# A change to a kernel

A Trainium2 kernel in Tile for eight cores. Each change is traced through the code before it is run; then its result is given, and at the end why.

## The inputs

From the reference program:

~~~python
kernel_name = 'mk_flamingo_gated_d1_seqx_r8_827809'
~~~

The reference program's inputs, by name, type and shape, before any split over the cores:

~~~text
x: bfloat16 [16, 256, 128]
ctx_1024: bfloat16 [16, 1601, 128]
g_xattn: bfloat16 [1]
g_ffn: bfloat16 [1]
L0_xattn_ln_g: bfloat16 [128]
L0_xattn_ln_b: bfloat16 [128]
L0_xattn_cln_g: bfloat16 [128]
L0_xattn_cln_b: bfloat16 [128]
L0_xattn_Wq: bfloat16 [128, 1024]
L0_xattn_Wkv: bfloat16 [128, 128]
L0_xattn_Wo: bfloat16 [1024, 128]
L0_xattn_Wff1: bfloat16 [128, 1024]
L0_xattn_Wff2: bfloat16 [512, 128]
L0_ffn_router_w: bfloat16 [8, 128]
L0_ffn_w1: bfloat16 [8, 128, 512]
L0_ffn_w2: bfloat16 [8, 512, 128]
~~~

## The kernel

This version passes the check below.

~~~python
from collections import deque
import concourse.bass as bass
import concourse.tile as tile
from concourse import mybir
from concourse.masks import make_identity
BF = mybir.dt.bfloat16
F32 = mybir.dt.float32
I32 = mybir.dt.int32
U32 = mybir.dt.uint32
AF = mybir.ActivationFunctionType
OP = mybir.AluOpType
AX = mybir.AxisListType
ET = mybir.EngineType
EPS = 1e-5
def input_shard_spec():
    c = ("core_a", "core_b", "hbm")
    return {"x": (c, None, None), "ctx_1024": (c, None, None)}
def kernel(tc, ins, outs):
    nc = tc.nc
    out = outs[0]
    V, A, G, PE = nc.vector, nc.scalar, nc.gpsimd, nc.tensor
    x, ctx = ins["x"], ins["ctx_1024"]
    with (
        tc.sbuf_pool(name="const", bufs=1) as cp,
        tc.sbuf_pool(name="work", bufs=2) as wp,
        tc.sbuf_pool(name="ptile", bufs=4) as ptp,
        tc.psum_pool(name="ps_s", bufs=2) as ps_s,
        tc.psum_pool(name="ps_o", bufs=2) as ps_o,
        tc.psum_pool(name="ps_m", bufs=2) as ps_m,
        tc.manual_schedule(engines={ET.PE, ET.Activation, ET.DVE, ET.Pool}),
    ):
        xs = cp.tile([128, 2, 2, 128], BF, name="xs")
        cx = cp.tile([128, 2, 12, 128], BF, name="cx")
        cxt = cp.tile([128, 128], BF, name="cxt")
        cxl = cp.tile([2, 128], BF, name="cxl")
        wq = cp.tile([128, 1024], BF, name="wq")
        wkk = cp.tile([128, 128], BF, name="wkk")
        wk2 = cp.tile([128, 128], BF, name="wk2")
        wo = cp.tile([128, 8, 128], BF, name="wo")
        wf1 = cp.tile([128, 1024], BF, name="wf1")
        wf2 = cp.tile([128, 4, 128], BF, name="wf2")
        rw = cp.tile([8, 128], BF, name="rw")
        w1 = cp.tile([128, 8, 512], BF, name="w1")
        w2 = cp.tile([128, 8, 4, 128], BF, name="w2")
        cvec = cp.tile([128, 4], BF, name="cvec")
        ident = cp.tile([128, 128], BF, name="ident")
        gg = cp.tile([128, 2], BF, name="gg")
        def cmain(b):
            return ctx[b, 0:1536, :].rearrange("(p t) d -> p t d", t=12)
        make_identity(nc, ident[:])
        nc.sync.dma_start(out=xs[:, 0], in_=x[0].rearrange("(p j) d -> p j d", j=2))
        nc.sync.dma_start(out=cx[:, 0, 0:4], in_=cmain(0)[:, 0:4])
        for i, n in enumerate(("ln_g", "ln_b", "cln_g", "cln_b")):
            nc.scalar.dma_start(out=cvec[:, i : i + 1], in_=ins["L0_xattn_" + n][:].rearrange("(p o) -> p o", o=1))
        nc.sync.dma_start(out=wkk[:, 0:128], in_=ins["L0_xattn_Wkv"][:, :])
        nc.sync.dma_start(out=wq[:], in_=ins["L0_xattn_Wq"][:, :])
        nc.sync.dma_start(out=cx[:, 0, 4:12], in_=cmain(0)[:, 4:12])
        for b in range(2):
            nc.sync.dma_start(out=cxt[b * 64 : (b + 1) * 64, :], in_=ctx[b, 1536:1600, :])
        nc.sync.dma_start(out=cxl[:], in_=ctx[:, 1600, :])
        nc.sync.dma_start(out=xs[:, 1], in_=x[1].rearrange("(p j) d -> p j d", j=2))
        nc.sync.dma_start(out=cx[:, 1], in_=cmain(1))
        G.dma_start(out=gg[:, 0:1], in_=ins["g_xattn"][:].partition_broadcast(128))
        G.dma_start(out=gg[:, 1:2], in_=ins["g_ffn"][:].partition_broadcast(128))
        nc.sync.dma_start(out=rw[:], in_=ins["L0_ffn_router_w"][:, :])
        nc.sync.dma_start(out=wf1[:], in_=ins["L0_xattn_Wff1"][:, :])
        nc.sync.dma_start(out=wo[:], in_=ins["L0_xattn_Wo"][:, :].rearrange("(c p) d -> p c d", p=128))
        nc.sync.dma_start(out=wf2[:], in_=ins["L0_xattn_Wff2"][:, :].rearrange("(c p) d -> p c d", p=128))
        nc.sync.dma_start(out=w1[:], in_=ins["L0_ffn_w1"][:, :, :].rearrange("e d h -> d e h"))
        for e in range(8):
            nc.sync.dma_start(out=w2[:, e], in_=ins["L0_ffn_w2"][e].rearrange("(c p) d -> p c d", p=128))
        cv32 = cp.tile([128, 4], F32, name="cv32")
        tg = cp.tile([128, 2], F32, name="tg")
        qT = cp.tile([128, 2, 2, 8, 128], BF, name="qT")
        kT = [cp.tile([128, 1536], BF, name=f"kT{b}") for b in range(2)]
        ktt = [cp.tile([128, 64], BF, name=f"ktt{b}") for b in range(2)]
        ktl = [cp.tile([128, 2], BF, name=f"ktl{b}") for b in range(2)]
        va = [cp.tile([128, 12, 65], BF, name=f"va{b}") for b in range(2)]
        vt = [cp.tile([128, 65], BF, name=f"vt{b}") for b in range(2)]
        vl = [cp.tile([128, 65], F32, name=f"vl{b}") for b in range(2)]
        iota = cp.tile([128, 8], F32, name="iota")
        half_neg = cp.tile([128, 1], F32, name="half_neg")
        G.memset(half_neg[:], -0.5)
        for b in range(2):
            G.memset(va[b][:, :, 64:65], 1.0)
            G.memset(vt[b][:, 64:65], 1.0)
            G.memset(vl[b][:, 64:65], 1.0)
            G.memset(ktl[b][:], 0.0)
        for e in range(8):
            G.memset(iota[:, e : e + 1], float(e))
        def ln_stats(srcs, np_=128, eps=EPS, between=None, pool=False, st=None):
            T = len(srcs)
            given = st is not None
            if not given:
                st = wp.tile([128, T, 6], F32, name="ln_st", tag=f"ln_st{T}")
            mv = wp.tile([128, T, 2], F32, name="ln_mv", tag=f"ln_mv{T}", bufs=4)
            rs = wp.tile([128, T], F32, name="ln_rs", tag=f"ln_rs{T}", bufs=4)
            for t, src in enumerate(srcs):
                if not given:
                    V.bn_stats(st[:np_, t], src)
            if between:
                between()
            for t in range(T):
                V.bn_aggr(mv[:np_, t], st[:np_, t])
            vv = wp.tile([128, T], F32, name="ln_vv", tag=f"ln_vv{T}")
            V.tensor_scalar_add(vv[:np_], mv[:np_, :, 1], eps)
            G.tensor_tensor(out=rs[:np_], in0=vv[:np_], in1=half_neg[:np_].to_broadcast([np_, T]), op=OP.pow)
            if not pool:
                return mv, rs
            nm = wp.tile([128, T], F32, name="ln_nm", tag=f"ln_nm{T}")
            V.tensor_scalar(out=nm[:], in0=mv[:, :, 0], scalar1=-1.0, scalar2=None, op0=OP.mult)
            return mv, rs, nm
        def ln_out(z, src, st, t, np_=128):
            mv, rs = st[0], st[1]
            V.tensor_scalar(out=z, in0=src, scalar1=mv[:np_, t, 0:1], scalar2=rs[:np_, t : t + 1], op0=OP.subtract, op1=OP.mult)
        def ln_out_pool(zs, srcs, st, t0):
            mv, rs, nm = st
            for t, (z, src) in enumerate(zip(zs, srcs)):
                G.tensor_scalar(out=z, in0=src, scalar1=nm[:, t0 + t : t0 + t + 1], scalar2=rs[:, t0 + t : t0 + t + 1], op0=OP.add, op1=OP.mult)
        def affine(eng, dst, src, k):
            if eng is A:
                A.activation(out=dst, in_=src, func=AF.Identity, scale=cv32[:, k : k + 1], bias=cv32[:, k + 1 : k + 2])
            else:
                V.tensor_scalar(out=dst, in0=src, scalar1=cv32[:, k : k + 1], scalar2=cv32[:, k + 1 : k + 2], op0=OP.mult, op1=OP.add)
        def copy(eng, dst, src):
            if eng is A:
                A.activation(out=dst, in_=src, func=AF.Copy)
            else:
                V.tensor_copy(dst, src)
        stats = {}
        xnT = cp.tile([128, 2, 2, 128], BF, name="xnT")
        zx = [cp.tile([128, 2, 128], BF, name=f"zx{b}") for b in range(2)]
        zc = [cp.tile([128, 12, 128], BF, name=f"zc{b}") for b in range(2)]
        cnT = [cp.tile([128, 1536], BF, name=f"cnT{b}") for b in range(2)]
        mpool, opool, spool = (ps_m, "m"), (ps_o, "o"), (ps_s, "s")
        def psum(p, shape, dt, name):
            return p[0].tile(shape, dt, name=name, tag=p[1])
        def x_tr(b, j, eng=V):
            pt = ps_m.tile([128, 128], BF, name="pt", tag="m")
            PE.transpose(pt[:], zx[b][:, j], ident[:])
            affine(eng, xnT[:, b, j], pt[:], 0)
        def scaled(eng, dst, src):
            if eng is A:
                A.activation(out=dst, in_=src, func=AF.Copy, scale=0.125)
            else:
                V.tensor_scalar(out=dst, in0=src, scalar1=0.125, scalar2=None, op0=OP.mult)
        def q_proj(b, j, c, engs=(V,), p=mpool):
            n = 4 // len(engs)
            for k, eng in enumerate(engs):
                pq = psum(p, [128, n, 128], F32, "pq")
                for i in range(n):
                    cc = 4 * c + k * n + i
                    PE.matmul(pq[:, i], lhsT=wq[:, cc * 128 : (cc + 1) * 128], rhs=xnT[:, b, j], start=True, stop=True)
                scaled(eng, qT[:, b, j, 4 * c + k * n : 4 * c + (k + 1) * n], pq[:])
        def kv_tr(b, t0, T, eng=V, p=mpool):
            pt = psum(p, [128, 4, 128], BF, "pt4")
            for t in range(T):
                PE.transpose(pt[:, t], zc[b][:, t0 + t], ident[:])
            affine(eng, cnT[b][:, t0 * 128 : (t0 + T) * 128], pt[:, 0:T].rearrange("p j t -> p (j t)"), 2)
        def k_mm(b, t0, T, eng=V, p=mpool):
            pk = psum(p, [128, 512], F32, "pk")
            PE.matmul(pk[:, 0 : T * 128], lhsT=wk2[:], rhs=cnT[b][:, t0 * 128 : (t0 + T) * 128], start=True, stop=True)
            copy(eng, kT[b][:, t0 * 128 : (t0 + T) * 128], pk[:, 0 : T * 128])
        def v_mm(b, t0, T, eng=V, p=mpool):
            pv = psum(p, [128, 4, 64], F32, "pv")
            for t in range(T):
                PE.matmul(pv[:, t], lhsT=cnT[b][:, (t0 + t) * 128 : (t0 + t + 1) * 128], rhs=wkk[:, 64:128], start=True, stop=True)
            copy(eng, va[b][:, t0 : t0 + T, 0:64], pv[:, 0:T])
        zt = cp.tile([128, 128], BF, name="zt")
        zl = cp.tile([2, 128], BF, name="zl")
        cnt = cp.tile([128, 2, 128], BF, name="cnt")
        cnl = cp.tile([128, 2, 128], BF, name="cnl")
        def tail_ln():
            stats["t"] = ln_stats([cxt[:]])
            stats["l"] = ln_stats([cxl[:]], 2)
        def tail_out():
            ln_out(zt[:], cxt[:], stats["t"], 0)
            ln_out(zl[:], cxl[:], stats["l"], 0, 2)
        def tail_tr():
            pt = ps_m.tile([128, 130], BF, name="ptt", tag="m")
            PE.transpose(pt[:, 0:128], zt[:], ident[:])
            PE.transpose(pt[:, 128:130], zl[:], ident[0:2, 0:2])
            for b in range(2):
                affine(V, cnt[:, b, 0:64], pt[:, b * 64 : (b + 1) * 64], 2)
                affine(V, cnl[:, b, 0:1], pt[:, 128 + b : 129 + b], 2)
                G.tensor_copy(cnt[:, b, 64:128], cnt[:, b, 0:64])
                G.tensor_copy(cnl[:, b, 1:128], cnl[:, b, 0:1].to_broadcast([128, 127]))
        def tail_mm(b):
            pk = ps_m.tile([128, 256], F32, name="pkt", tag="m")
            PE.matmul(pk[:, 0:64], lhsT=wk2[:], rhs=cnt[:, b, 0:64], start=True, stop=True)
            PE.matmul(pk[:, 64:65], lhsT=wk2[:], rhs=cnl[:, b, 0:1], start=True, stop=True)
            PE.matmul(pk[:, 128:192], lhsT=cnt[:, b, :], rhs=wkk[:, 64:128], start=True, stop=True)
            PE.matmul(pk[:, 192:256], lhsT=cnl[:, b, :], rhs=wkk[:, 64:128], start=True, stop=True)
            V.tensor_copy(ktt[b][:], pk[:, 0:64])
            V.tensor_copy(ktl[b][0:64, 0:1], pk[0:64, 64:65])
            V.tensor_copy(ktl[b][64:128, 1:2], pk[64:128, 64:65])
            V.tensor_copy(vt[b][:, 0:64], pk[:, 128:192])
            V.tensor_copy(vl[b][:, 0:64], pk[:, 192:256])
        oi = [cp.tile([128, 16, 65], F32, name=f"oi{i}") for i in range(2)]
        base = [cp.tile([128, 16, 65], F32, name=f"base{i}") for i in range(2)]
        on = [cp.tile([128, 16, 64], BF, name=f"on{q}") for q in range(4)]
        plast = [cp.tile([128, 16], F32, name=f"pl{q}") for q in range(4)]
        rec = cp.tile([128, 4, 16, 1], F32, name="rec")
        def qcols(q, c, half):
            return qT[64 * half : 64 * half + 64, q // 2, q % 2, 4 * c : 4 * c + 4, :].rearrange("p h t -> p (h t)")
        def heads(t, c, half):
            return t[:, 8 * c + half : 8 * c + half + 7 : 2]
        def p_last(q):
            ps = ps_m.tile([128, 16], F32, name="psl", tag="m")
            for h in range(8):
                PE.matmul(ps[:, 2 * h : 2 * h + 2], lhsT=qT[:, q // 2, q % 2, h, :], rhs=ktl[q // 2][:], start=True, stop=True)
            src = ps[:]
            if shift["on"]:
                tmp = wp.tile([128, 16], F32, name="pltmp")
                V.tensor_add(tmp[:], ps[:], nmb[q][:])
                src = tmp[:]
            A.activation(out=plast[q][:], in_=src, func=AF.Exp)
            bc = plast[q][:].rearrange("p (h o) -> p h o", o=1).to_broadcast([128, 16, 65])
            G.tensor_mul(base[q % 2][:], bc, vl[q // 2][:].rearrange("p (o d) -> p o d", o=1).to_broadcast([128, 16, 65]))
        def finish_heads(q, c, os_, extra=None):
            tmp = [wp.tile([128, 4, 65], F32, name="otmp", bufs=4) for _ in range(2)]
            for half in range(2):
                V.tensor_add(tmp[half][:], heads(oi[q % 2], c, half), os_[half][:])
            for half in range(2):
                r = heads(rec[:, q], c, half)
                V.reciprocal(r, tmp[half][:, :, 64:65])
                eng = V if q == 3 and c == 1 and half == 0 else G
                eng.tensor_mul(heads(on[q], c, half), tmp[half][:, :, 0:64], r.to_broadcast([128, 4, 64]))
        shift = {"on": False}
        nmb = [cp.tile([128, 16], BF, name=f"nmb{q}") for q in range(4)]
        nrow = cp.tile([1, 4, 16, 128], BF, name="nrow")
        ones = cp.tile([128, 128], BF, name="ones")
        G.memset(ones[:], 1.0)
        def score(dst, lhsT, q, c, half):
            on_ = shift["on"]
            PE.matmul(dst, lhsT=lhsT, rhs=qcols(q, c, half), start=True, stop=not on_)
            if on_:
                n = dst.shape[0]
                PE.matmul(dst.rearrange("p (h t) -> p h t", h=4), lhsT=ones[0:1, 0:n], rhs=heads(nrow[:, q], c, half), start=False, stop=True)
        def row_max(q):
            b, j = q // 2, q % 2
            nm = wp.tile([128, 16], F32, name="nm16")
            for h in range(16):
                r = slice(64 * (h % 2), 64 * (h % 2) + 64)
                lhsT = qT[r, b, j, h // 2, :]
                m2 = wp.tile([128, 2], F32, name="m2")
                s = [ps_s.tile([128, 1024], F32, name="s", tag="s") for _ in range(2)]
                for t in range(3):
                    PE.matmul(s[t // 2][:, (t % 2) * 512 : (t % 2) * 512 + 512], lhsT=lhsT, rhs=kT[b][r, t * 512 : (t + 1) * 512], start=True, stop=True)
                PE.matmul(s[1][:, 512:576], lhsT=lhsT, rhs=ktt[b][r, :], start=True, stop=True)
                PE.matmul(s[1][:, 576:577], lhsT=lhsT, rhs=ktl[b][r, h % 2 : h % 2 + 1], start=True, stop=True)
                V.tensor_reduce(out=m2[:, 0:1], in_=s[0][:], axis=AX.X, op=OP.max)
                V.tensor_reduce(out=m2[:, 1:2], in_=s[1][:, 0:577], axis=AX.X, op=OP.max)
                V.tensor_reduce(out=nm[:, h : h + 1], in_=m2[:], axis=AX.X, op=OP.max)
            V.tensor_scalar(out=nmb[q][:], in0=nm[:], scalar1=-1.0, scalar2=None, op0=OP.mult)
            pt = ps_m.tile([16, 128], BF, name="ptn", tag="m")
            PE.transpose(pt[:], nmb[q][:], ident[:])
            nt = wp.tile([16, 128], BF, name="nt")
            V.tensor_copy(nt[:], pt[:])
            nc.sync.dma_start(out=nrow[:, q].rearrange("o h t -> o (h t)"), in_=nt[:])
        class Tail:
            def __init__(self, q):
                self.q = q
            def qk(self, s):
                kt = ktt[self.q // 2]
                for c in range(2):
                    for half in range(2):
                        score(s[64 * c : 64 * c + 64, half * 512 : (half + 1) * 512], kt[64 * half : 64 * half + 64, :], self.q, c, half)
            def pv(self, p):
                self.part(p, 0)
                return lambda: self.part(p, 1)
            def part(self, p, c):
                q = self.q
                os_ = [ps_m.tile([128, 4, 65], F32, name="om", tag="m") for _ in range(2)]
                r = slice(64 * c, 64 * c + 64)
                for half in range(2):
                    for i in range(4):
                        k = half * 4 + i
                        PE.matmul(os_[half][:, i], lhsT=p[r, k * 128 : (k + 1) * 128], rhs=vt[q // 2][r, :], start=i == 0, stop=True, skip_group_check=True)
                if q == 0 and c == 0:
                    finish_heads(q, c, os_)
                else:
                    for half in range(2):
                        V.tensor_add(heads(oi[q % 2], c, half), heads(base[q % 2], c, half), os_[half][:])
        class Main:
            def __init__(self, q, c, t, os_):
                self.q, self.c, self.t, self.os = q, c, t, os_
            def qk(self, s):
                b = self.q // 2
                for half in range(2):
                    score(s[:, half * 512 : (half + 1) * 512], kT[b][64 * half : 64 * half + 64, self.t * 128 : (self.t + 1) * 128], self.q, self.c, half)
            def pv(self, p):
                q, c, t = self.q, self.c, self.t
                if t == 0:
                    self.os.extend(ps_o.tile([128, 4, 65], F32, name="o", tag="o") for _ in range(2))
                for half in range(2):
                    o = self.os[half]
                    for i in range(4):
                        k = half * 4 + i
                        PE.matmul(o[:, i], lhsT=p[:, k * 128 : (k + 1) * 128], rhs=va[q // 2][:, t], start=t == 0 and i == 0, stop=t == 11, skip_group_check=True)
                if t == 11:
                    if q == 0 and c == 0:
                        for half in range(2):
                            V.tensor_copy(heads(oi[0], c, half), self.os[half][:])
                    else:
                        finish_heads(q, c, self.os)
        def quarter(q):
            steps = []
            for c in range(2):
                os_ = []
                steps += [Main(q, c, t, os_) for t in range(12)]
            steps.insert(20 if q == 0 else 6, Tail(q))
            return steps
        table = {}
        def at(i, fn):
            table.setdefault(i, []).append(fn)
        def run_attention(steps):
            ps = []
            n = len(steps)
            rest = None
            for i in range(n + 2):
                if i < n:
                    s = ps_s.tile([128, 1024], F32, name="s", tag="s")
                    steps[i].qk(s)
                    p = ptp.tile([128, 1024], BF, name="p", tag="p")
                    A.activation(out=p[:], in_=s[:], func=AF.Exp)
                    ps.append(p)
                if rest:
                    rest()
                rest = steps[i - 2].pv(ps[i - 2]) if i >= 2 else None
                for fn in table.pop(i, ()):
                    fn()
            assert not table
        aT = cp.tile([128, 4, 512], BF, name="aT")
        fg = [cp.tile([128, 512], F32, name=f"fg{c}") for c in range(2)]
        fh = [cp.tile([128, 512], F32, name=f"fh{c}") for c in range(2)]
        ft = [cp.tile([128, 512], F32, name=f"ft{c}") for c in range(2)]
        def ff_mm(c):
            ph = ps_m.tile([128, 512], F32, name="ph", tag="m")
            PE.matmul(ph[:], lhsT=wf1[:, c * 128 : (c + 1) * 128], rhs=xnT[:].rearrange("p b j t -> p (b j t)"), start=True, stop=True)
            return ph
        def ff_gate(c):
            ph = ff_mm(4 + c)
            V.tensor_copy(fg[c % 2][:], ph[:])
            A.activation(out=ft[c % 2][:], in_=fg[c % 2][:], func=AF.Tanh, scale=0.5)
        def ff_h(c):
            ph = ff_mm(c)
            V.tensor_mul(fh[c % 2][:], ph[:], fg[c % 2][:])
        def ff_act(c):
            G.tensor_scalar(out=ft[c % 2][:], in0=ft[c % 2][:], scalar1=0.5, scalar2=0.5, op0=OP.mult, op1=OP.add)
            G.tensor_mul(aT[:, c], ft[c % 2][:], fh[c % 2][:])
        x2 = cp.tile([128, 4, 128], F32, name="x2")
        zT = cp.tile([128, 4, 128], BF, name="zT")
        cw = cp.tile([128, 4, 8], F32, name="cw")
        wr = cp.tile([128, 8], BF, name="wr")
        oT = [cp.tile([128, 8, 128], BF, name=f"oT{q}") for q in range(2)]
        z2 = [cp.tile([128, 128], BF, name=f"z2{q}") for q in range(2)]
        def consts2():
            prw = ps_m.tile([128, 8], BF, name="prw", tag="m")
            PE.transpose(prw[:], rw[:], ident[0:8, 0:8])
            V.tensor_copy(wr[:], prw[:])
            A.activation(out=tg[:], in_=gg[:], func=AF.Tanh)
        def o_tr(q, g):
            pt = ps_m.tile([128, 4, 128], BF, name="pto", tag="m")
            for i in range(4):
                c = g * 4 + i
                PE.transpose(pt[:, i], on[q][:, 2 * c : 2 * c + 2, :].rearrange("p h d -> p (h d)"), ident[:])
            V.tensor_copy(oT[q % 2][:, g * 4 : (g + 1) * 4], pt[:])
        def o_proj(q):
            po = ps_m.tile([128, 128], F32, name="po", tag="m")
            for c in range(4):
                PE.matmul(po[:], lhsT=aT[:, c, q * 128 : (q + 1) * 128], rhs=wf2[:, c], start=c == 0, stop=False)
            for c in range(8):
                PE.matmul(po[:], lhsT=oT[q % 2][:, c], rhs=wo[:, c], start=False, stop=c == 7)
            V.scalar_tensor_tensor(out=x2[:, q], in0=po[:], scalar=tg[:, 0:1], in1=xs[:, q // 2, q % 2], op0=OP.mult, op1=OP.add)
        def x2_ln(q):
            stats[q] = ln_stats([x2[:, q]])
        def x2_out(q):
            ln_out(z2[q % 2][:], x2[:, q], stats[q], 0)
        def z_tr(q):
            pt = ps_m.tile([128, 128], BF, name="ptz", tag="m")
            PE.transpose(pt[:], z2[q % 2][:], ident[:])
            V.tensor_copy(zT[:, q], pt[:])
        rt = {}
        def router_a(q):
            pr = ps_m.tile([128, 8], F32, name="pr", tag="m")
            lg = wp.tile([128, 8], F32, name="lg")
            mx = wp.tile([128, 8], F32, name="mx")
            ix = wp.tile([128, 8], U32, name="ix")
            fx = wp.tile([128, 8], F32, name="fx")
            e = wp.tile([128, 8], F32, name="re")
            t = wp.tile([128, 8], F32, name="rt")
            k = wp.tile([128, 8], F32, name="rk")
            sm = wp.tile([128, 4], F32, name="rsm")
            rt[q] = (lg, fx, e, t, k, sm)
            PE.matmul(pr[:], lhsT=zT[:, q], rhs=wr[:], start=True, stop=True)
            V.tensor_copy(lg[:], pr[:])
            V.max(mx[:], lg[:])
            V.max_index(ix[:], mx[:], lg[:])
            V.tensor_copy(fx[:], ix[:])
            V.tensor_scalar(out=lg[:], in0=lg[:], scalar1=mx[:, 0:1], scalar2=None, op0=OP.subtract)
        def router_b(q):
            lg, fx, e, t, k, sm = rt[q]
            A.activation(out=t[:], in_=lg[:], func=AF.Tanh, scale=0.5)
        def router_c(q):
            lg, fx, e, t, k, sm = rt[q]
            V.tensor_scalar(out=e[:], in0=t[:], scalar1=-1.0, scalar2=1.0, op0=OP.mult, op1=OP.add)
            V.reciprocal(e[:], e[:])
            V.scalar_tensor_tensor(out=e[:], in0=t[:], scalar=1.0, in1=e[:], op0=OP.add, op1=OP.mult)
            V.tensor_scalar(out=k[:], in0=iota[:], scalar1=fx[:, 0:1], scalar2=None, op0=OP.is_equal)
            V.scalar_tensor_tensor(out=k[:], in0=iota[:], scalar=fx[:, 1:2], in1=k[:], op0=OP.is_equal, op1=OP.add)
            V.tensor_mul(t[:], k[:], e[:])
            V.tensor_reduce(out=sm[:, 0:1], in_=e[:], axis=AX.X, op=OP.add)
            V.tensor_reduce(out=sm[:, 1:2], in_=t[:], axis=AX.X, op=OP.add)
            V.scalar_tensor_tensor(out=sm[:, 2:3], in0=sm[:, 0:1], scalar=1e-9, in1=sm[:, 1:2], op0=OP.mult, op1=OP.add)
            V.reciprocal(sm[:, 3:4], sm[:, 2:3])
            V.tensor_scalar(out=cw[:, q], in0=t[:], scalar1=sm[:, 3:4], scalar2=tg[:, 1:2], op0=OP.mult, op1=OP.mult)
        mine = cp.tile([128, 4, 128], BF, name="mine")
        def moe_first(qs, e):
            n = len(qs)
            rhs = zT[:, qs[0] : qs[0] + n].rearrange("p q t -> p (q t)")
            g = wp.tile([128, 4, n * 128], BF, name="gl", tag=f"gl{n}", bufs=3)
            per = 1 if n > 2 else 4 // n
            for hh in range(4 // (2 * per)) if per < 4 else range(1):
                s = ps_s.tile([128, 2, 512], F32, name="mh", tag="s")
                for bank in range(2 if per < 4 else 1):
                    for i in range(per):
                        c = (hh * 2 + bank) * per + i
                        PE.matmul(s[:, bank, i * n * 128 : (i + 1) * n * 128], lhsT=w1[:, e, c * 128 : (c + 1) * 128], rhs=rhs, start=True, stop=True)
                if per == 4:
                    A.activation(out=g[:].rearrange("p c t -> p (c t)"), in_=s[:, 0], func=AF.Gelu)
                else:
                    A.activation(out=g[:, hh * 2 * per : (hh + 1) * 2 * per].rearrange("p (k c) t -> p k (c t)", k=2), in_=s[:, :, 0 : per * n * 128], func=AF.Gelu)
            return g
        def moe_second(qs, e, g):
            n = len(qs)
            y = ps_o.tile([128, n, 128], F32, name="my", tag="o")
            for i in range(n):
                for c in range(4):
                    PE.matmul(y[:, i], lhsT=g[:, c, i * 128 : (i + 1) * 128], rhs=w2[:, e, c], start=c == 0, stop=c == 3)
            for i in range(n):
                q = qs[i]
                dst = x2[:, q]
                if e == 7:
                    dst = wp.tile([128, 128], BF, name="mine_v")[:] if shift["on"] else mine[:, q]
                V.scalar_tensor_tensor(out=dst, in0=y[:, i], scalar=cw[:, q, e : e + 1], in1=x2[:, q], op0=OP.mult, op1=OP.add)
                if e == 7 and shift["on"]:
                    G.tensor_copy(mine[:, q], dst)
        every = [cp.tile([128, 8, 2, 128], BF, name=f"every{b}") for b in range(2)]
        def gather(pieces):
            shared = [every[b][:, :, j : j + n] for b, j, n in pieces]
            with tc.collective(replica_groups=[list(range(8))], shared_outs=shared, sems=1) as cc:
                (recv,) = cc.sems
                for (b, j, n), dst in zip(pieces, shared):
                    q = 2 * b + j
                    cc.remote_dma_broadcast_einops(dst.rearrange("p r q d -> p r (q d)"), mine[:, q : q + n].rearrange("p q d -> p (q d)"), remote_sem=recv, repeat="R p f -> S p R f")
                cc.wait_inc(recv, 16 * len(pieces), acquire=shared)
        def store(b):
            dst = out[:, :, :].rearrange("(r b) (p j) d -> b p r (j d)", b=2, j=2)
            nc.sync.dma_start(out=dst[b], in_=every[b][:].rearrange("p r j d -> p r (j d)"))
        def moe(groups, pre={}, post={}):
            pend = deque()
            for k, (qs, e) in enumerate([(qs, e) for qs in groups for e in range(8)]):
                g = moe_first(qs, e)
                if k in pre:
                    pre[k]()
                while len(pend) > (k > 1):
                    moe_second(*pend.popleft())
                pend.append((qs, e, g))
                if k in post:
                    post[k]()
            while pend:
                moe_second(*pend.popleft())
        flag = cp.tile([1, 1], I32, name="flag")
        def check_sums():
            ok = wp.tile([128, 64], F32, name="ok")
            okm = wp.tile([128, 1], BF, name="okm")
            r = rec[:].rearrange("p q h o -> p (q h o)")
            V.tensor_scalar(out=ok[:], in0=r, scalar1=1e30, scalar2=None, op0=OP.is_lt)
            V.scalar_tensor_tensor(out=ok[:], in0=r, scalar=1e-30, in1=ok[:], op0=OP.is_gt, op1=OP.mult)
            V.tensor_reduce(out=okm[:], in_=ok[:], axis=AX.X, op=OP.min)
            return okm
        def sum_flag(okm):
            pf = ps_m.tile([1, 1], F32, name="pf", tag="m")
            PE.matmul(pf[:], lhsT=okm[:], rhs=ones[:, 0:1], start=True, stop=True)
            V.tensor_scalar(out=flag[:], in0=pf[:], scalar1=127.5, scalar2=None, op0=OP.is_lt)
        def base_q0():
            for half in range(2):
                dst = heads(oi[0], 0, half)
                G.tensor_add(dst, dst, heads(base[0], 0, half))
        def attention():
            run_attention(quarter(0) + quarter(1) + quarter(2) + quarter(3))
        post_steps = (lambda q: o_tr(q, 0), lambda q: o_tr(q, 1), o_proj, x2_ln, x2_out, z_tr, router_a, router_b, router_c)
        def again():
            for q in range(4):
                row_max(q)
            shift["on"] = True
            p_last(0)
            p_last(1)
            at(18, base_q0)
            at(36, lambda: p_last(2))
            at(62, lambda: p_last(3))
            attention()
            for q in range(4):
                for fn in post_steps:
                    fn(q)
            moe([[0, 1], [2], [3]])
        EPS2 = EPS * EPS / (1.0 + EPS)
        def ctx_stats(b, t0, T):
            stats[b, t0] = ln_stats([cx[:, b, t0 + t] for t in range(T)], pool=T == 4)
        def ctx_out(b, t0, nv, np_):
            src = [cx[:, b, t0 + t] for t in range(nv + np_)]
            z = [zc[b][:, t0 + t] for t in range(nv + np_)]
            if np_:
                ln_out_pool(z[nv:], src[nv:], stats[b, t0], nv)
            for t in range(nv):
                ln_out(z[t], src[t], stats[b, t0], t)
        warm = cp.tile([128, 512], BF, name="warm")
        V.memset(warm[:], 0.0)
        for _ in range(8):
            pw = ps_s.tile([128, 512], F32, name="pw", tag="s")
            PE.matmul(pw[:], lhsT=warm[:, 0:128], rhs=warm[:], start=True, stop=True)
        def gain_x():
            V.tensor_scalar(out=cv32[:, 0:1], in0=cvec[:, 0:1], scalar1=(1.0 + EPS) ** -0.5, scalar2=None, op0=OP.mult)
            V.tensor_copy(cv32[:, 1:2], cvec[:, 1:2])
        stx = ln_stats([xs[:, 0, 0], xs[:, 0, 1]], eps=EPS2, pool=True)
        ctx_stats(0, 0, 2)
        gain_x()
        ln_out(zx[0][:, 0], xs[:, 0, 0], stx, 0)
        stats[0, 2] = ln_stats([cx[:, 0, 2], cx[:, 0, 3]], between=lambda: ctx_out(0, 0, 2, 0))
        V.tensor_copy(cv32[:, 2:4], cvec[:, 2:4])
        A.activation(out=wk2[:, 0:64], in_=wkk[:, 0:64], func=AF.Copy)
        A.activation(out=wk2[:, 64:128], in_=wkk[:, 0:64], func=AF.Copy)
        x_tr(0, 0, A)
        q_proj(0, 0, 0, (A, A), p=spool)
        kv_tr(0, 0, 2, V, p=opool)
        k_mm(0, 0, 2, A, p=mpool)
        part = {}
        def stats_part(key, srcs, first):
            if first:
                part[key] = wp.tile([128, 4, 6], F32, name="ln_st", tag="ln_st4")
            for t, src in srcs:
                V.bn_stats(part[key][:, t], src)
        stats_part(1, [(t, cx[:, 0, 4 + t]) for t in range(4)], True)
        ctx_out(0, 2, 2, 0)
        stats[0, 4] = ln_stats([None] * 4, pool=True, st=part[1], between=lambda: kv_tr(0, 2, 2, V, p=opool))
        v_mm(0, 0, 2, V)
        def kv_group(b, t0, i, j, k):
            at(i, lambda: kv_tr(b, t0, 4))
            at(j, lambda: k_mm(b, t0, 4))
            at(k, lambda: v_mm(b, t0, 4))
        at(0, lambda: k_mm(0, 2, 2))
        def warm_pe():
            pw = ps_m.tile([128, 512], F32, name="pwm", tag="m")
            PE.matmul(pw[:], lhsT=warm[:, 0:128], rhs=warm[:], start=True, stop=True)
        at(0, lambda: stats_part(2, [(t, cx[:, 0, 8 + t]) for t in range(2)], True))
        at(0, lambda: ctx_out(0, 4, 2, 2))
        at(1, lambda: v_mm(0, 2, 2))
        at(2, lambda: kv_tr(0, 4, 4))
        at(2, lambda: stats_part(2, [(t, cx[:, 0, 8 + t]) for t in range(2, 4)], False))
        at(3, lambda: k_mm(0, 4, 4))
        def g3_stats():
            stats[0, 8] = ln_stats([None] * 4, pool=True, st=part[2])
        at(3, g3_stats)
        at(4, lambda: v_mm(0, 4, 4))
        at(4, lambda: ctx_out(0, 8, 2, 2))
        at(5, lambda: ln_out_pool([zx[0][:, 1]], [xs[:, 0, 1]], stx, 1))
        kv_group(0, 8, 6, 7, 8)
        for i in (1, 2, 4, 5):
            at(i, warm_pe)
        at(9, lambda: q_proj(0, 0, 1))
        at(10, tail_ln)
        at(12, tail_out)
        at(14, tail_tr)
        at(15, lambda: tail_mm(0))
        at(16, lambda: x_tr(0, 1))
        at(17, lambda: p_last(0))
        at(18, base_q0)
        at(18, lambda: q_proj(0, 1, 0))
        at(20, lambda: q_proj(0, 1, 1))
        at(24, lambda: p_last(1))
        at(25, consts2)
        def x1_stats():
            stats["x"] = ln_stats([xs[:, 1, 0], xs[:, 1, 1]], eps=EPS2)
        def x1_out():
            for j in range(2):
                ln_out(zx[1][:, j], xs[:, 1, j], stats["x"], j)
        at(16, x1_stats)
        at(19, x1_out)
        at(28, lambda: [x_tr(1, j) for j in range(2)])
        def ctx_half(b, t0, half):
            stats_part((b, t0), [(t, cx[:, b, t0 + t]) for t in range(2 * half, 2 * half + 2)], half == 0)
        def ctx_end(b, t0):
            stats[b, t0] = ln_stats([None] * 4, pool=True, st=part[b, t0])
        for t0, (h0, h1, end, o, tr, k, v) in ((0, (24, 25, 27, 29, 31, 32, 35)), (4, (29, 30, 31, 33, 36, 37, 38)), (8, (32, 35, 37, 38, 41, 42, 43))):
            at(tr, lambda t0=t0: kv_tr(1, t0, 4))
            at(k, lambda t0=t0: k_mm(1, t0, 4))
            at(v, lambda t0=t0: v_mm(1, t0, 4))
            at(h0, lambda t0=t0: ctx_half(1, t0, 0))
            at(h1, lambda t0=t0: ctx_half(1, t0, 1))
            at(end, lambda t0=t0: ctx_end(1, t0))
            at(o, lambda t0=t0: ctx_out(1, t0, 2, 2))
        at(44, lambda: tail_mm(1))
        for c in range(2):
            at(45 + c, lambda c=c: q_proj(1, 0, c))
            at(61 + 2 * c, lambda c=c: q_proj(1, 1, c))
        at(48, lambda: p_last(2))
        at(74, lambda: p_last(3))
        for c, (a, b, d) in enumerate(((47, 49, 51), (50, 52, 54), (53, 55, 56), (56, 57, 60))):
            at(a, lambda c=c: ff_gate(c))
            at(b, lambda c=c: ff_h(c))
            at(d, lambda c=c: ff_act(c))
        for q, when in ((0, (60, 62, 65, 66, 68, 70, 71, 72, 75)), (1, (66, 67, 69, 70, 73, 76, 77, 78, 81)), (2, (79, 80, 82, 83, 86, 88, 90, 92, 95))):
            for i, fn in zip(when, post_steps):
                at(i, lambda fn=fn, q=q: fn(q))
        attention()
        moe(
            [[0, 1], [2], [3]],
            {},
            {2: lambda: (o_tr(3, 0), o_tr(3, 1)), 3: lambda: (o_proj(3), x2_ln(3), stats.update(ok=check_sums())), 5: lambda: (x2_out(3), sum_flag(stats["ok"])), 6: lambda: z_tr(3), 7: lambda: router_a(3), 9: lambda: (router_b(3), router_c(3))},
        )
        redo = nc.values_load(flag[0:1, 0:1], min_val=0, max_val=1)
        with tc.If(redo > 0):
            again()
        gather([(0, 0, 2)])
        store(0)
        gather([(1, 0, 1)])
        gather([(1, 1, 1)])
        store(1)
~~~

## The check

Each version is built for the chip and then run in the instruction-level simulator with its race detector on. The run must end, and the outputs must be finite and agree with the reference within bounds. A version can fail by a data race, a semaphore race, a deadlock, NaN or inf, wrong values, a read of memory that it has not written, or a refusal by the build. The simulator fills memory that was never written with NaN and refuses most reads of bytes that still belong to an earlier tile. Tile gives a tile its slot at its first write; tiles of one tag take their slots in the order in which the code first writes them, while other ready work may be reordered; a deadlock over slots is found when the kernel is built.

## Change 1, to the kernel above

~~~diff
--- before.py
+++ after.py
@@ -381,8 +381,8 @@
             pt = ps_m.tile([128, 128], BF, name="ptz", tag="m")
             PE.transpose(pt[:], z2[q % 2][:], ident[:])
             V.tensor_copy(zT[:, q], pt[:])
-        rt = {}
-        def router_a(q):
+        router_ops = {}
+        def router_start(q):
             pr = ps_m.tile([128, 8], F32, name="pr", tag="m")
             lg = wp.tile([128, 8], F32, name="lg")
             mx = wp.tile([128, 8], F32, name="mx")
@@ -392,29 +392,36 @@
             t = wp.tile([128, 8], F32, name="rt")
             k = wp.tile([128, 8], F32, name="rk")
             sm = wp.tile([128, 4], F32, name="rsm")
-            rt[q] = (lg, fx, e, t, k, sm)
             PE.matmul(pr[:], lhsT=zT[:, q], rhs=wr[:], start=True, stop=True)
             V.tensor_copy(lg[:], pr[:])
-            V.max(mx[:], lg[:])
-            V.max_index(ix[:], mx[:], lg[:])
-            V.tensor_copy(fx[:], ix[:])
-            V.tensor_scalar(out=lg[:], in0=lg[:], scalar1=mx[:, 0:1], scalar2=None, op0=OP.subtract)
+            router_ops[q] = deque((
+                lambda: V.max(mx[:], lg[:]),
+                lambda: V.max_index(ix[:], mx[:], lg[:]),
+                lambda: V.tensor_copy(fx[:], ix[:]),
+                lambda: V.tensor_scalar(out=lg[:], in0=lg[:], scalar1=mx[:, 0:1], scalar2=None, op0=OP.subtract),
+                lambda: A.activation(out=t[:], in_=lg[:], func=AF.Tanh, scale=0.5),
+                lambda: V.tensor_scalar(out=e[:], in0=t[:], scalar1=-1.0, scalar2=1.0, op0=OP.mult, op1=OP.add),
+                lambda: V.tensor_scalar(out=k[:], in0=iota[:], scalar1=fx[:, 0:1], scalar2=None, op0=OP.is_equal),
+                lambda: V.reciprocal(e[:], e[:]),
+                lambda: V.scalar_tensor_tensor(out=k[:], in0=iota[:], scalar=fx[:, 1:2], in1=k[:], op0=OP.is_equal, op1=OP.add),
+                lambda: V.scalar_tensor_tensor(out=e[:], in0=t[:], scalar=1.0, in1=e[:], op0=OP.add, op1=OP.mult),
+                lambda: V.tensor_mul(t[:], k[:], e[:]),
+                lambda: V.tensor_reduce(out=sm[:, 0:1], in_=e[:], axis=AX.X, op=OP.add),
+                lambda: V.tensor_reduce(out=sm[:, 1:2], in_=t[:], axis=AX.X, op=OP.add),
+                lambda: V.scalar_tensor_tensor(out=sm[:, 2:3], in0=sm[:, 0:1], scalar=1e-9, in1=sm[:, 1:2], op0=OP.mult, op1=OP.add),
+                lambda: V.reciprocal(sm[:, 3:4], sm[:, 2:3]),
+                lambda: V.tensor_scalar(out=cw[:, q], in0=t[:], scalar1=sm[:, 3:4], scalar2=tg[:, 1:2], op0=OP.mult, op1=OP.mult),
+            ))
+        def router_go(q, n):
+            for _ in range(n):
+                router_ops[q].popleft()()
+        def router_a(q):
+            router_start(q)
+            router_go(q, 4)
         def router_b(q):
-            lg, fx, e, t, k, sm = rt[q]
-            A.activation(out=t[:], in_=lg[:], func=AF.Tanh, scale=0.5)
+            router_go(q, 1)
         def router_c(q):
-            lg, fx, e, t, k, sm = rt[q]
-            V.tensor_scalar(out=e[:], in0=t[:], scalar1=-1.0, scalar2=1.0, op0=OP.mult, op1=OP.add)
-            V.reciprocal(e[:], e[:])
-            V.scalar_tensor_tensor(out=e[:], in0=t[:], scalar=1.0, in1=e[:], op0=OP.add, op1=OP.mult)
-            V.tensor_scalar(out=k[:], in0=iota[:], scalar1=fx[:, 0:1], scalar2=None, op0=OP.is_equal)
-            V.scalar_tensor_tensor(out=k[:], in0=iota[:], scalar=fx[:, 1:2], in1=k[:], op0=OP.is_equal, op1=OP.add)
-            V.tensor_mul(t[:], k[:], e[:])
-            V.tensor_reduce(out=sm[:, 0:1], in_=e[:], axis=AX.X, op=OP.add)
-            V.tensor_reduce(out=sm[:, 1:2], in_=t[:], axis=AX.X, op=OP.add)
-            V.scalar_tensor_tensor(out=sm[:, 2:3], in0=sm[:, 0:1], scalar=1e-9, in1=sm[:, 1:2], op0=OP.mult, op1=OP.add)
-            V.reciprocal(sm[:, 3:4], sm[:, 2:3])
-            V.tensor_scalar(out=cw[:, q], in0=t[:], scalar1=sm[:, 3:4], scalar2=tg[:, 1:2], op0=OP.mult, op1=OP.mult)
+            router_go(q, 11)
         mine = cp.tile([128, 4, 128], BF, name="mine")
         def moe_first(qs, e):
             n = len(qs)
@@ -617,7 +624,7 @@
         moe(
             [[0, 1], [2], [3]],
             {},
-            {2: lambda: (o_tr(3, 0), o_tr(3, 1)), 3: lambda: (o_proj(3), x2_ln(3), stats.update(ok=check_sums())), 5: lambda: (x2_out(3), sum_flag(stats["ok"])), 6: lambda: z_tr(3), 7: lambda: router_a(3), 9: lambda: (router_b(3), router_c(3))},
+            {2: lambda: (o_tr(3, 0), o_tr(3, 1)), 3: lambda: (o_proj(3), x2_ln(3), stats.update(ok=check_sums())), 5: lambda: (x2_out(3), sum_flag(stats["ok"])), 6: lambda: z_tr(3), 7: lambda: router_start(3)} | {k: (lambda n=n: router_go(3, n)) for k, n in zip((8, 9, 10, 11, 12, 13, 14, 15, 16, 17), (1, 1, 2, 1, 2, 2, 2, 2, 2, 1))},
         )
         redo = nc.values_load(flag[0:1, 0:1], min_val=0, max_val=1)
         with tc.If(redo > 0):
~~~

### Trace

1. Hunks in order.
 - Hunk 1: dict `rt` becomes `router_ops`, and `router_a` becomes `router_start`. The tile calls (`pr` in tag "m"; `lg, mx, ix, fx, re, rt, rk, rsm` in `wp`, bufs=2) stay.
 - Hunk 2: the matmul into `pr` and `V.tensor_copy(lg[:], pr[:])` are still emitted at once. Sixteen later instructions go into a deque of lambdas. `router_go(q, n)` emits n of them. `router_a/b/c` become start+4, 1 and 11. Two `k` instructions change place relative to `e`.
 - Hunk 3: the `post` dict of the main `moe` call. Key 7 runs only `router_start(3)`, key 9's old entry goes, and keys 8 to 17 run `router_go(3, n)`.
 No shape, bank, pool size or hand-placed semaphore changes.

2. Count of the deque. In order: max (1), max_index (2), fx copy (3), subtract (4), tanh (5), `e=1-t` (6), `k=is_equal` (7), reciprocal e (8), k second compare (9), e product (10), `t=k*e` (11), reduce e (12), reduce t (13), sm 2:3 (14), reciprocal sm (15), cw (16). The wrappers take 4+1+11 = 16. Hunk 3 takes 1+1+2+1+2+2+2+2+2+1 = 16 over ten keys, 8 to 17, zipped with ten numbers. No pop from an empty deque and no leftover instruction.

3. Do the lambdas bind the right objects? `lg, mx, ix, fx, e, t, k, sm` are locals of one `router_start` call and are not rebound after the deque is built, so each q has its own cells; `q` is the parameter. In hunk 3, `lambda n=n: router_go(3, n)` fixes n per key, and the comprehension's `k` is only the dict key. `{...} | {...}` merges disjoint keys 2,3,5,6,7 and 8..17. The old key 9 is gone, so nothing runs twice. `moe` calls `post[k]()` with no argument, which fits the default. `deque` is imported in the first line. Binding is sound.

4. Does moving the two `k` instructions alter values? Old order: e=1-t, recip, e product, k, k. New: e=1-t, k, recip, k, e product. The `k` pair reads `iota`, `fx` and its own `k`; the `e` trio reads `t` and `e`. Neither reads the other. `fx` is written at 3, before 7 and 9. `t` keeps the tanh until 11, after its last tanh reader at 10; `t=k*e` then reads final k and e. 12 to 16 are as before. Same arithmetic, same values.

5. Main question: is `cw[:, 3]` emitted before its first reader? `moe` enumerates k=0..23: `[0,1]` on 0..7, `[2]` on 8..15, `[3]` on 16..23. By hand:
 - k=0: pend empty, append 0.
 - k=1: bound is `k > 1` = 0, so second(0) runs; append 1.
 - k=2: length 1 is not above 1; append, pend = {1,2}.
 - k=3: second(1) runs; append 3, pend = {2,3}.
 - k=10: second(8), the first reader of `cw[:, 2]`, written by table step 95.
 - k=17: second(15), group `[2]` e=7; then append 17; then `post[17]` emits instruction 16, the write of `cw[:, 3]`.
 - k=18: second(16), reading `cw[:, 3, 0:1]`.
 The write is emitted one trip before the first read, both on V, and Tile sees the write first. There is no read of unwritten bytes. The margin is a single trip, but program order decides it, not timing.

6. `zT[:, 3]` is read by `moe_first([3], 0)` at k=16 and by the router matmul at post 7. `z_tr(3)` writes it at post 6. Both reads come later. `x2[:, 3]` comes from `o_proj(3)` at post 3, and `moe_second` first updates it at k=18; unchanged.

7. Slots in `wp`. Could stretching q=3's router over ten trips exhaust a two-slot tag? q=2's router is placed at table steps 90, 92, 95; run_attention covers 100 steps plus 2 and asserts the table empty, so its instructions are all emitted before `moe`. q=3's tiles take the slots q=1 used, whose last readers sit at step 81. In trips 7 to 17 no other code allocates these tags: `moe_first` uses `gl2` or `gl1`, `moe_second` uses `mine_v` only with shift on, `check_sums` and LN use their own. First writes of `rk`, `re`, `rsm` come late, yet no later tile of those tags precedes them. No slot wait forms there.

8. `pr` in PSUM tag "m", bufs=2: its only reader is the `lg` copy, emitted in `router_start` beside the matmul. No lambda reads `pr`, so the slot is not held over the stretched part. `again` allocates more "m" tiles only after all this.

9. Can A, V and PE now wait in a ring? The A queue at trip 11: Gelu(11), then tanh, which needs V's subtract from post 10. Before it on V stand second(8) at trip 10 and earlier work. second(8) needs PE's `y`, which needs Gelu(8), ahead of the tanh on A. Then V's `e=1-t` at post 12 needs the tanh, placed on A at post 11. Before it V has second(10), needing Gelu(10), also earlier on A. PE's `my` slots in `ps_o` are freed by those V instructions; its `mh` slots by Gelus. Every wait points to something placed earlier in the trace, so no ring closes.

10. New neighbours on V: a router instruction now sits next to `scalar_tensor_tensor` on `x2`. At trip 16: second(14) writes `x2[:, 2]` from `cw[:, 2, 6]`; then 14 and 15 write `sm`. At trip 17: second(15) writes `mine[:, 2]`, then `cw[:, 3]`, a different slice from `cw[:, 2]`. The Trainium skill's VectorE page warns that its DRAIN does not make a same-engine read after write safe, and that a `[P,1]` statistic used as the next scalar is read stale without a semaphore. Pairs of this kind (for example max then subtract on `mx[:, 0:1]`, 15 then 16 on `sm[:, 3:4]`) are ordinary tile accesses, and Tile derives their semaphores from the access history recorded when the lambda is called; none is inside a critical section.

11. Operand legality: each lambda holds the same call with the same operands as its removed line, SBUF throughout, on V or A. Where the tanh between Gelus needs a table load, the compiler places it; the Trainium skill's ScalarE page prices a switch but gives no change of result. Closed.

12. Rerun path: `again` calls `fn(q)` over `post_steps`, which holds `router_a, router_b, router_c`, still defined. `router_a` calls `router_start`, which replaces `router_ops[q]` with a fresh deque, so 16 are consumed per q before the plain `moe([[0, 1], [2], [3]])`. No other line uses dict `rt`; the remaining "rt" is a tile name.

13. Weighing: no fault found. The riskiest access is the late write of `cw[:, 3]` against `moe_second([3], 0)`; it is closed by `while len(pend) > (k > 1)`, which puts that reader at k=18, after `post[17]`. The slots of the stretched tiles have no competitor. The forecast is a pass.

Verdict before the run: it passes the check (chance of passing: 96 in 100).

### Result

The version passed the check.

## Why change 1 passed

A near version read memory that it had not written, or went out of bounds:

~~~text
concourse.bass_interp.WorkerFailure: Worker process crashed during simulation: 1 (exit code 1), 2 (exit code 1), 3 (exit code 1), 4 (exit code 1), 5 (exit code 1), 6 (exit code 1), 7 (exit code 1), 8 (exit code 1)
Worker 1 raised RuntimeError: Attempt to read data for sbuf tensor cw_237 (id: 78) accessed memory that's uninitialized
(The other workers' errors are in this exception's `raised`, and on stderr.)
~~~

From that version to this one:

~~~diff
--- before.py
+++ after.py
@@ -625,5 +625,5 @@
             [[0, 1], [2], [3]],
             {},
-            {2: lambda: (o_tr(3, 0), o_tr(3, 1)), 3: lambda: (o_proj(3), x2_ln(3), stats.update(ok=check_sums())), 5: lambda: (x2_out(3), sum_flag(stats["ok"])), 6: lambda: z_tr(3), 7: lambda: router_start(3)} | {k: (lambda n=n: router_go(3, n)) for k, n in zip((8, 9, 10, 12, 13, 14, 15, 16, 17, 18, 19, 20), (1, 1, 2, 1, 2, 2, 1, 2, 1, 1, 1, 1))},
+            {2: lambda: (o_tr(3, 0), o_tr(3, 1)), 3: lambda: (o_proj(3), x2_ln(3), stats.update(ok=check_sums())), 5: lambda: (x2_out(3), sum_flag(stats["ok"])), 6: lambda: z_tr(3), 7: lambda: router_start(3)} | {k: (lambda n=n: router_go(3, n)) for k, n in zip((8, 9, 10, 11, 12, 13, 14, 15, 16, 17), (1, 1, 2, 1, 2, 2, 2, 2, 2, 1))},
         )
         redo = nc.values_load(flag[0:1, 0:1], min_val=0, max_val=1)
~~~

The likeliest break was the first read of `cw[:, 3]`. In `moe`, `while len(pend) > (k > 1)` runs, from k=3 on, the second half of item k-2 in trip k, so `moe_second([3], 0)`, item 16, runs at k=18 and reads `scalar=cw[:, q, e : e + 1]`. The only writer of `cw[:, 3]` is the sixteenth lambda. The passing counts reach 1, 2, 4, 5, 7, 9, 11, 13, 15 and 16 at keys 8 to 17, so `post[17]` emits that write one trip before the read. Both are vector instructions, traced in that order.

The near version also hands out 16 lambdas, but over keys 8 to 20 without 11: the running count is 13 at key 17, 14 at 18, 15 at 19 and 16 at 20. Items 16, 17 and 18 are therefore consumed at k=18, 19 and 20, before `post[20]` writes `cw[:, 3]`. The message names `cw_237` as uninitialized, which fits; it does not name the instruction, so item 16 as the reader is likely.

The rule is that a read traced before its writer has nothing to wait for, and the simulator refuses a vector instruction's read of never-written SBUF bytes. It comes from the code's order and the message. A total of 16 was right in both versions; what decides is where the last one falls.

On a chip. No chip run of this version is shown, and a pass in the simulator leaves that open.

The trace in hindsight. The forecast was right, and step 5 decided it: it ran the `pend` queue by hand, put the write at `post[17]` and the read at k=18, and noted a margin of a single trip. The near version's failure confirms that this margin was the real risk. Step 2's count of sixteen holds but could not have separated the two versions. The pass settles the doubts over slots in step 7 and a ring of waits in step 9 for the build and the simulator; the stale-read hazard of step 10 on silicon was not run.

To carry over. When a deferred instruction list is spread over the trips of a software-pipelined loop, sum the counts trip by trip and check that the lambda writing a result is emitted before the instruction that first reads it; a correct total is not enough.
